# A change to a kernel

A Trainium2 kernel in raw Bass. Each change is traced through the code before it is run; then its result is given, and at the end why.

## The inputs

From the reference program:

~~~python
kernel_name = 'mk_prb_d1_jaxref_r8_7e50cd'
~~~

The reference program's inputs, by name, type and shape:

~~~text
L0_attn_hidden_states: float32 [2, 1024, 512]
L0_attn_scales_q: float32 [4, 4096]
L0_attn_scales_k: float32 [4, 1024]
L0_attn_scales_v: float32 [4, 1024]
L0_attn_scales_o: float32 [32, 512]
L0_attn_qw_q: int32 [512, 4096]
L0_attn_qw_k: int32 [512, 1024]
L0_attn_qw_v: int32 [512, 1024]
L0_attn_qw_o: int32 [4096, 512]
L0_ffn_W_base: float32 [512, 512]
L0_ffn_b_base: float32 [512]
L0_ffn_W_router: float32 [8, 512]
L0_ffn_A_stack: float32 [8, 16, 512]
L0_ffn_B_stack: float32 [8, 512, 16]
~~~

## The kernel

This version passes the check below. Parts that the changes do not touch are left out, as marked.

~~~python
import concourse.bass as bass
from concourse import mybir
from contextlib import ExitStack
import numpy as np
P = 128
BATCH, TOKENS, HID = 2, 1024, 512
NT = TOKENS // P
KT = HID // P
HALF = 512
NKV, REP = 8, 4
NEXP, RANK = 8, 16
ER = NEXP * RANK
AR = ER + NEXP
ZERO = 8.0
EPS = 1e-5
# ... lines 16 to 21 stand in the diff
INPUTS = ["k", "q0", "v", "q1", "q2", "q3"]
PREPARED = ["o0", "o1", "q0", "k", "v", "o2", "o3", "q1", "q2", "q3"]
# ... lines 24 to 37 left out
def unit(u, last):
    parts, tail = fillers(u, last)
    steps = [("turn_v", u, 0), ("turn_v", u, 1)]
    for h in range(REP):
        for c, pattern in ((0, EARLY), (1, LATE if h + 1 < REP else LAST)):
# ... lines 43 to 51 left out
            for letter in pattern.split():
                if of[letter]:
                    steps.append(of[letter].pop(0))
            assert not any(of.values()), (h, c, of)
# ... lines 56 to 75 stand in the diff
    for u in range(UNITS):
        order[u] = [(u, w) if w[0] == "o" else (u + 1, w) for w in PREPARED if w[0] == "o" or u + 1 < UNITS]
    return order
def length(step):
# ... lines 80 to 86 stand in the diff
        if s[0] == "scores":
# ... lines 88 to 97 left out
def behind(steps, us, *kinds):
    at = begins(steps)
    due, n = [[] for _ in at], 0
    for k, s in enumerate(steps):
        if s[0] in kinds:
            while n < len(steps) and at[n] < at[k] + length(s) + us:
                n += 1
            due[n].append(s)
    return due
def weights_due(steps, us):
# ... lines 108 to 121 stand in the diff
            n = 1 if s[3] < 4 else 2
        elif s[0] in size:
# ... lines 124 to 127 left out
            at = 0
# ... lines 129 to 135 stand in the diff
    def new(self, sem, value):
        if value <= self.known.get(sem.num, 0):
            return False
        self.known[sem.num] = value
        return True
def build_program(nc, x, scales_q, scales_k, scales_v, scales_o, qw_q, qw_k, qw_v, qw_o,
# ... lines 142 to 144 left out
    ALU, ACT, AX = mybir.AluOpType, mybir.ActivationFunctionType, mybir.AxisListType
    STEPS = tensor_order()
    PLACES = ring_places(STEPS)
# ... lines 148 to 157 stand in the diff
    weight_number = {uw: n for n, uw in enumerate(uw for of in weight_order().values() for uw in of)}
# ... lines 159 to 161 left out
    with ctx:
        def sb(name, shape, dt=f32):
            return ctx.enter_context(nc.sbuf_tensor(name, shape, dt))
        def sem(name):
            return ctx.enter_context(nc.semaphore(name))
        xnT_high = sb("xnT_high", [P, KT, TOKENS], f32r)
        xnT_low = sb("xnT_low", [P, KT, TOKENS], f32r)
        Y = sb("Y", [P, NT, HID])
# ... lines 170 to 177 left out
        prob_at = [P * i * (i + 1) // 2 for i in range(NT + 1)]
        probs = sb("probs", [P, prob_at[NT]])
        PT_high = sb("PT_high", [P, TURNS, HALF], f32r)
        PT_low = sb("PT_low", [P, TURNS, HALF], f32r)
        ctx_high = sb("ctx_high", [P, REP, TOKENS], f32r)
# ... lines 183 to 190 stand in the diff
        ctx_f = sb("ctx_f", [P, HALF])
        ident = sb("ident", [P, P])
        mask_row = sb("mask_row", [P, TOKENS], bf16)
        ones_r = sb("ones_r", [1, P], f32r)
# ... lines 195 to 197 left out
        stats = sb("stats", [P, NT, 6])
        mv = sb("mv", [P, NT, 2])
        var = sb("var", [P, NT])
        rstd = sb("rstd", [P, NT])
        newton = sb("newton", [P, NT])
        ids = sb("ids", [P, NEXP])
        route = sb("route", [P, 4, NT, NEXP])
        best = sb("best", [P, NT, 8])
# ... lines 206 to 226 stand in the diff
        o_full = sem("o_full")
        negmax_ready = sem("negmax_ready")
        pt_low = sem("pt_low")
        ring_read = sem("ring_read")
        rinv_ready = sem("rinv_ready")
        ctx_made = sem("ctx_made")
# ... lines 233 to 237 left out
        rope_terms = sem("rope_terms")
        rope_sum = sem("rope_sum")
        rope_done = sem("rope_done")
        ctx_done = sem("ctx_done")
        w_done = sem("w_done")
# ... lines 243 to 252 stand in the diff
        sqrt_done = sem("sqrt_done")
        xn_ready = sem("xn_ready")
        logits_ready = sem("logits_ready")
        route_exp = sem("route_exp")
        hidden_ready = sem("hidden_ready")
        stored = sem("stored")
        dve_own = sem("dve_own")
        pool_own = sem("pool_own")
        def weight_source(u, w):
# ... lines 262 to 265 left out
            q, s, rep, h = columns[w]
# ... lines 267 to 272 stand in the diff
            at, n, _ = PLACES[step]
            return ring[:, at, :] if n == 1 else ring[:, at:at + n, :]
# ... lines 275 to 294 left out
        x_tiles = x.rearrange("b (t p) h -> b p t h", p=P)
# ... lines 296 to 300 left out
        def _(sp):
            seen = Seen()
            def load_weight(u, w):
                n = weight_number[u, w]
                if n >= 2:
                    if seen.new(w_done, n - 1):
                        sp.wait_ge(w_done, n - 1)
                src, scales = weight_source(u, w)
                dst, sdst = raw[:, n % 2, :], scl[:, n % 2, :]
                if w[0] != "o":
                    dst = dst.rearrange("p (k n) -> p k n", k=KT)
                    sdst = sdst.rearrange("p (k n) -> p k n", k=KT)
                sp.dma_start(dst, src).then_inc(w_loaded[n % 2], 16)
                sp.dma_start(sdst, scales).then_inc(w_loaded[n % 2], 16)
# ... lines 315 to 323 left out
            def load_sums(u, h, c):
                n = head_number[u, h, c]
                if seen.new(r_stored, 16 * n):
                    sp.wait_ge(r_stored, 16 * n)
                if n > 1:
                    if seen.new(ctx_made, n - 1):
                        sp.wait_ge(ctx_made, n - 1)
# ... lines 331 to 357 stand in the diff
                        store_sums(u, h, c)
# ... lines 359 to 363 left out
                for _, u, p, t in outputs[n]:
# ... lines 365 to 371 stand in the diff
        def _(pool):
            seen = Seen()
            own_count = [0]
            def own(instruction):
                instruction.then_inc(pool_own, 1)
                own_count[0] += 1
                if seen.new(pool_own, own_count[0]):
                    pool.wait_ge(pool_own, own_count[0])
            def scale_weight(u, w):
                n = weight_number[u, w]
                if seen.new(w_loaded[n % 2], 32 * (n // 2 + 1)):
                    pool.wait_ge(w_loaded[n % 2], 32 * (n // 2 + 1))
                as_float = raw[:, n % 2, :].bitcast(f32)
                own(nc.gpsimd.tensor_scalar(as_float, raw[:, n % 2, :], -ZERO, 1.0, ALU.add, ALU.mult))
                own(nc.gpsimd.tensor_tensor(out=scl[:, n % 2, :], in0=as_float, in1=scl[:, n % 2, :], op=ALU.mult))
            def split_weight(u, w):
                n, slot = weight_number[u, w], WEIGHTS.index(w)
# ... lines 389 to 394 stand in the diff
                    pool.wait_ge(rope_terms, n)
                nc.gpsimd.tensor_tensor(out=rope_a[:, n % 2, :], in0=rope_a[:, n % 2, :], in1=rope_b[:, n % 2, :],
                                        op=ALU.add).then_inc(rope_sum, 1)
# ... lines 398 to 404 left out
            def context_low(u, h, c):
                if seen.new(ctx_high_done, head_number[u, h, c]):
                    pool.wait_ge(ctx_high_done, head_number[u, h, c])
                nc.gpsimd.tensor_tensor(out=ctx_low[:, h, half(c)], in0=ctx_f[:, :],
                                        in1=ctx_high[:, h, half(c)].bitcast(f32),
                                        op=ALU.subtract).then_inc(ctx_done, 1)
# ... lines 411 to 419 stand in the diff
                        rope_low(u, w, c)
# ... lines 421 to 426 stand in the diff
                for u, w in splits[n]:
# ... lines 428 to 431 left out
        def _(act):
# ... lines 433 to 465 stand in the diff
                copy(dst, src).then_inc(pt_high, 1)
# ... lines 467 to 478 left out
            def rope_high(u, w, c):
# ... lines 480 to 482 left out
                copy((K_high if w == "k" else Q_high)[:, half(c)], rope_a[:, n % 2, :]).then_inc(rope_high_done, 1)
            def context_high(u, h, c):
                if seen.new(ctx_made, head_number[u, h, c]):
                    act.wait_ge(ctx_made, head_number[u, h, c])
# ... lines 487 to 499 stand in the diff
                    if w == "v":
# ... lines 501 to 503 left out
                        rope_high(u, w, c)
# ... lines 505 to 515 stand in the diff
            own_count = [0]
            def own(instruction):
                instruction.then_inc(dve_own, 1)
# ... lines 519 to 584 stand in the diff
            def over_tiles(ap):
# ... lines 586 to 593 stand in the diff
                for t in range(NT):
                    last = nc.vector.max(best[:, t, :], route[:, 1, t, :])
# ... lines 596 to 602 left out
                for n in range(2):
# ... lines 604 to 606 left out
                    own(nc.vector.tensor_tensor(out=one_hot, in0=over_tiles(ids[:, :]),
                                                in1=by_tile(best_id[:, :, n]), op=ALU.is_equal))
# ... lines 609 to 624 stand in the diff
                if seen.new(ring_full, ring_number[step]):
                    dve.wait_ge(ring_full, ring_number[step])
# ... lines 627 to 632 stand in the diff
                nc.vector.tensor_tensor(out=b[64:128, :], in0=ps[0:64, :], in1=sin_sb[0:64, half(c)],
                                        op=ALU.mult).then_inc(rope_terms, 1)
# ... lines 635 to 651 left out
            def norm(u, h, c):
# ... lines 653 to 661 left out
                nc.vector.tensor_tensor(out=ctx_f[:, :].rearrange("p (t q) -> p t q", t=4), in0=tiles,
                                        in1=R_sb[:, :].rearrange("p (q t) -> p t q", t=4),
                                        op=ALU.mult).then_inc(ctx_made, 1)
            def add(u, p, t):
# ... lines 666 to 681 stand in the diff
                    if s[0] == "turn_x" and s[2] + 2 < NT:
# ... lines 683 to 691 left out
                for kind, u, *of in others[n]:
                    if kind == "output":
                        add(u, *of)
# ... lines 695 to 716 stand in the diff
            def product(dst, pairs, start=True, stop=True):
                terms = [t for (lh, ll), (rh, rl) in pairs for t in ((lh, rh), (lh, rl), (ll, rh))]
                for n, (lhs, rhs) in enumerate(terms):
                    mm = nc.tensor.matmul(dst, lhs, rhs, start=start and n == 0, stop=stop and n == len(terms) - 1)
                return mm
            def both(high, low, *at):
                return high[at], low[at]
            def lin(name, lo=0, hi=None):
                at, size = LIN[name]
                hi = size if hi is None else hi
                return lin_high[:, at + lo:at + hi], lin_low[:, at + lo:at + hi]
            def take_ring(step):
                for before in PLACES[step][2]:
# ... lines 730 to 737 left out
                    elif before[0] == "project":
# ... lines 739 to 746 stand in the diff
                if turn_number[step] > TURNS:
                    need = turn_number[step] - TURNS
                    if seen.new(pt_low, need):
                        pe.wait_ge(pt_low, need)
            def has_turned(*step):
# ... lines 752 to 799 stand in the diff
                    .then_inc(ring_full, 1)
# ... lines 801 to 838 left out
            def values(u, h, c, j):
                has_turned("turn", u, h, c, j)
                if j == 0:
                    has_turned("turn_v", u, 0)
                    has_turned("turn_v", u, 1)
                    n = head_number[u, h, c]
                    if n > 1:
                        if seen.new(ctx_made, n - 1):
                            pe.wait_ge(ctx_made, n - 1)
                last = j == 4 * c + 3
                at = slice(max(0, j - 4 * c) * P, HALF)
                mm = product(O_ps[:, at], [(both(V_high, V_low, slice(None), j),
                                            both(PT_high, PT_low, slice(None), j % TURNS, at))],
                             start=j == 0, stop=last)
                if last:
                    mm.then_inc(o_full, 1)
            def output(u, p, t):
# ... lines 856 to 865 left out
                product(place(step), [(both(ctx_high, ctx_low, slice(None), h, tile),
                                       both(W_high, W_low, slice(None), WEIGHTS.index(f"o{h}"))) for h in heads])\
# ... lines 868 to 882 stand in the diff
                    turn_v(*of)
# ... lines 884 to 913 left out
        "expert_ids": np.tile(np.arange(NEXP, dtype=np.float32), (P, 1)),
# ... lines 915 to 922 left out
~~~

## The check

Each version is built for the chip and then run in the instruction-level simulator with its race detector on. The run must end, and the outputs must be finite and agree with the reference within bounds. A version can fail by a data race, a semaphore race, a deadlock, NaN or inf, wrong values, a read of memory that it has not written, or a refusal by the build. The simulator fills memory that was never written with NaN and refuses most reads of bytes that still belong to an earlier tile. The race detector takes semaphore waits and drains, with what follows from them, as order. Queue order serves between TensorE's matmuls and transposes, except in the row-tile case below; on another engine it does not order a compute instruction's write after an earlier compute instruction's read, whatever the distance. It also counts as data races, when nothing orders them, two engines on one PSUM bank and 32-partition quadrant, reads included; two matmuls from different row tiles of one tiling mode into one bank and quadrant; and two Pool instructions in which different Q7 cores both read or both write the same 16 partitions, the cores being counted from each operand's start partition. A wait on an engine's compute instruction covers its earlier compute instructions. Most reads of SBUF or PSUM bytes last written under another tensor's name are refused, padding included.

## Change 1, to the kernel above

~~~diff
--- before.py
+++ after.py
@@ -16,6 +16,8 @@
 SCALING = 2.0
 MASKED = -3.0e38
 UNITS = BATCH * NKV
+STARTED = (1, 0)
+PARKED = STARTED[0]
 RING, TURNS = 4, 3
 WEIGHT_SPAN = 125.0
 WEIGHTS = ["k", "q0", "v", "q1", "q2", "q3", "o0", "o1", "o2", "o3"]
@@ -56,20 +58,20 @@
     return steps + tail
 def tensor_order():
     steps = []
-    for b in range(BATCH):
-        u = b * NKV
+    for b in STARTED:
         steps += [("turn_x", b, 0)]
         for t in range(NT):
             if t + 1 < NT:
                 steps.append(("turn_x", b, t + 1))
-            steps.append(("linear", b, t))
-        steps += [("project", u, "k", 0), ("project", u, "k", 1), ("project", u, "q0", 0), ("project", u, "q0", 1)]
-        steps += [("turn_hidden", b, 0), ("turn_hidden", b, 1)]
-        steps += [("lowrank", b, 0), ("lowrank", b, 1), ("project", u, "v", 0), ("project", u, "v", 1),
-                  ("lowrank", b, 2), ("lowrank", b, 3)]
-        steps += [("scores", u, 0, i) for i in range(4)]
-        for g in range(NKV):
-            steps += unit(u + g, g == NKV - 1)
+            steps.append(("lora_a", b, t))
+        steps += [("base", b, t) for t in range(4)] + [("turn_hidden", b, 0), ("turn_hidden", b, 1)]
+        steps += [("lora_b", b, t) for t in range(4)]
+        for t in range(4, NT):
+            steps += [("base", b, t), ("lora_b", b, t)]
+    steps += [("project", 0, w, c) for w in ("k", "q0", "v") for c in range(2)]
+    steps += [("scores", 0, 0, i) for i in range(4)]
+    for u in range(UNITS):
+        steps += unit(u, u == UNITS - 1)
     return steps
 def weight_order():
     order = {-1: [(0, w) for w in INPUTS]}
@@ -80,7 +82,7 @@
     kind = step[0]
     if kind == "scores":
         return 0.18 * (step[3] + 1)
-    return {"project": 2.8, "values": 0.7, "output": 1.4, "linear": 4.5, "lowrank": 1.4}.get(kind, 0.44)
+    return {"project": 2.8, "values": 0.7, "output": 1.4, "lora_a": 1.4, "base": 3.2, "lora_b": 0.7}.get(kind, 0.44)
 def begins(steps):
     at, t, rotated, acted = [], 0.0, {}, {}
     for s in steps:
@@ -108,14 +110,13 @@
     at = begins(steps)
     began = [at[steps.index(("turn_v", u, 0))] for u in range(UNITS)]
     due = [[] for _ in at]
-    for u in range(UNITS):
-        weights = weight_order()[u]
+    for u, weights in weight_order().items():
         for k, w in enumerate(weights):
-            t = began[u] + WEIGHT_SPAN * k / len(weights) + us
+            t = (began[u] if u >= 0 else 10.0) + WEIGHT_SPAN * k / len(PREPARED) + us
             due[sum(x < t for x in at[:-1])].append(w)
     return due
 def ring_places(steps):
-    size = {"project": 1, "output": 1, "linear": 2, "lowrank": 2}
+    size = {"project": 1, "output": 1, "lora_a": 1, "base": 1}
     held, places, at = [None] * RING, {}, 0
     for s in steps:
         if s[0] == "scores":
@@ -129,7 +130,7 @@
         places[s] = (at, n, [x for x in dict.fromkeys(held[at:at + n]) if x])
         held[at:at + n] = [s] * n
         at = (at + n) % RING
-    return places
+    return places | {s: places["base", *s[1:]] for s in steps if s[0] == "lora_b"}
 class Seen:
     def __init__(self):
         self.known = {}
@@ -148,10 +149,11 @@
     def numbers(*kinds):
         return {s: n + 1 for n, s in enumerate(s for s in STEPS if s[0] in kinds)}
     TURNED = ("turn", "turn_v", "turn_x", "turn_hidden")
-    ring_number = numbers("project", "scores", "output", "linear", "lowrank")
+    ring_number = numbers("project", "scores", "output", "lora_a", "lora_b")
     turn_number = numbers(*TURNED)
     score_number = {s[1:]: n for s, n in numbers("scores").items()}
-    read_number = numbers("output", "linear", "lowrank")
+    read_number = numbers("output", "lora_b")
+    a_number = numbers("lora_a")
     rope_number = {s[1:]: n + 1 for n, s in enumerate(s for s in STEPS if s[0] == "project" and s[2] != "v")}
     value_number = {s[1:]: n + 1 for n, s in enumerate(s for s in STEPS if s[0] == "project" and s[2] == "v")}
     head_number = {s[1:4]: n + 1 for n, s in enumerate(s for s in STEPS if s[0] == "values" and s[4] == 4 * s[3] + 3)}
@@ -183,8 +185,8 @@
         ctx_low = sb("ctx_low", [P, REP, TOKENS], f32r)
         cos_sb = sb("cos_sb", [P, TOKENS])
         sin_sb = sb("sin_sb", [P, TOKENS])
-        rope_a = sb("rope_a", [P, 2, HALF])
-        rope_b = sb("rope_b", [P, 2, HALF])
+        rope = sb("rope", [P, 4, HALF])
+        rope_a, rope_b = rope[:, 0:2, :], rope[:, 2:4, :]
         raw = sb("raw", [P, 2, HID], i32)
         scl = sb("scl", [P, 2, HID])
         R_sb = sb("R_sb", [P, HALF])
@@ -206,21 +208,24 @@
         best_at = sb("best_at", [P, NT, 8], u32)
         best_id = sb("best_id", [P, NT, 8])
         column = sb("column", [P, 2, NT])
-        router = sb("router", [P, NT, NEXP])
         lin_high = ctx_high[:, :, :].rearrange("p a b -> p (a b)")
         lin_low = ctx_low[:, :, :].rearrange("p a b -> p (a b)")
-        LIN = {"base": (0, KT * HID), "ar": (KT * HID, KT * AR), "b": (KT * HID + KT * AR, HID)}
+        LIN = {"ar": (0, KT * AR), "b": (KT * AR, HID), "base": (KT * AR + HID, KT * HID)}
         lin_bias = KT * HID + KT * AR + HID
         lin_raw = probs[:, 2 * HID:2 * HID + lin_bias]
         bias_raw = R_sb[0:1, :]
+        rows = (rope[:, :, :], probs[:, 2 * HID:6 * HID].rearrange("p (t h) -> p t h", t=4))
         xn = probs[:, 0:2 * HID].rearrange("p (n h) -> p n h", n=2)
-        hidden = probs[:, 3 * NT * P:4 * NT * P]
+        lora = probs[:, prob_at[NT] - NT * AR:].rearrange("p (t n) -> p t n", t=NT)
+        hidden, router = lora[:, :, 0:ER], lora[:, :, ER:AR]
         hT_high = PT_high[:, 0:2, :].rearrange("p a b -> p (a b)").rearrange("p (t n) -> p t n", t=NT)
         hT_low = PT_low[:, 0:2, :].rearrange("p a b -> p (a b)").rearrange("p (t n) -> p t n", t=NT)
         VT = probs[:, prob_at[4]:prob_at[4] + TOKENS]
         ring = ctx.enter_context(nc.psum_tensor("ring", [P, RING, HALF], f32))
         turned_ps = [ctx.enter_context(nc.psum_tensor(f"turned{n}", [P, HALF], f32)) for n in range(TURNS)]
         O_ps = ctx.enter_context(nc.psum_tensor("O_ps", [P, HALF], f32))
+        xn_parked = [nc.dram_tensor(f"xn_parked{n}", (P, KT, TOKENS), f32, kind="Internal").ap() for n in range(2)]
+        y_parked = nc.dram_tensor("y_parked", (P, NT, HID), f32, kind="Internal").ap()
         row_sums = nc.dram_tensor("row_sums", (4, HALF), f32, kind="Internal").ap()
         ring_full = sem("ring_full")
         turned = sem("turned")
@@ -243,10 +248,18 @@
         w_loaded = [sem(f"w_loaded{n}") for n in range(2)]
         r_stored = sem("r_stored")
         r_loaded = sem("r_loaded")
-        const_loaded = sem("const_loaded")
+        eye_loaded = sem("eye_loaded")
+        mask_loaded = sem("mask_loaded")
+        rope_loaded = sem("rope_loaded")
+        rows_loaded = [sem(f"rows_loaded{c}") for c in range(2)]
+        ids_loaded = sem("ids_loaded")
+        xn_put = [sem(f"xn_put{c}") for c in range(2)]
+        y_put = [sem(f"y_put{c}") for c in range(2)]
+        xn_back = [sem(f"xn_back{c}") for c in range(2)]
+        a_read = sem("a_read")
         consts_ready = sem("consts_ready")
-        x_loaded = sem("x_loaded")
-        lin_loaded = sem("lin_loaded")
+        y_loaded = [sem(f"y_loaded{c}") for c in range(2)]
+        lin_loaded = {name: sem(f"{name}_loaded") for name in (*LIN, "bias")}
         lin_high_done = sem("lin_high_done")
         lin_done = sem("lin_done")
         var_ready = sem("var_ready")
@@ -267,6 +280,8 @@
             at = slice((g * rep + h) * P, (g * rep + h + 1) * P)
             return (q.rearrange("(k p) n -> p k n", p=P)[:, :, at],
                     s.rearrange("(a k) n -> a k n", a=1)[:, :, at].to_broadcast([P, KT, P]))
+        def nth(b):
+            return STARTED.index(b)
         def half(c):
             return slice(c * HALF, (c + 1) * HALF)
         def place(step):
@@ -331,27 +346,51 @@
                 row = row_sums[n % 4].rearrange("(a n) -> a n", a=1)
                 sp.dma_start(R_sb[:, :], row.to_broadcast([P, HALF])).then_inc(r_loaded, 16)
             def load_x(b, c):
-                if b:
-                    if seen.new(stored, 16 * (2 * (b - 1) + c + 1)):
-                        sp.wait_ge(stored, 16 * (2 * (b - 1) + c + 1))
+                if b != PARKED:
+                    if seen.new(y_put[c], 16):
+                        sp.wait_ge(y_put[c], 16)
                 tiles = slice(4 * c, 4 * c + 4)
-                sp.dma_start(Y[:, tiles, :], x_tiles[b][:, tiles, :]).then_inc(x_loaded, 16)
+                sp.dma_start(Y[:, tiles, :], x_tiles[b][:, tiles, :]).then_inc(y_loaded[c], 16)
+            def load_rows(c):
+                if c:
+                    if seen.new(lin_done, 4):
+                        sp.wait_ge(lin_done, 4)
+                sp.dma_start(rows[c], x_tiles[STARTED[1]][:, 4 * c:4 * c + 4, :]).then_inc(rows_loaded[c], 16)
+            def park_xn(c):
+                need = turn_number["turn_x", PARKED, 4 * c + 3]
+                if seen.new(pt_low, need):
+                    sp.wait_ge(pt_low, need)
+                for dst, src in zip(xn_parked, (xnT_high, xnT_low)):
+                    sp.dma_start(dst[:, :, half(c)], src[:, :, half(c)].bitcast(f32)).then_inc(xn_put[c], 16)
+            def park_y(c):
+                need = read_number["lora_b", PARKED, 4 * c + 3]
+                if seen.new(ring_read, need):
+                    sp.wait_ge(ring_read, need)
+                tiles = slice(4 * c, 4 * c + 4)
+                sp.dma_start(y_parked[:, tiles, :], Y[:, tiles, :]).then_inc(y_put[c], 16)
+            def load_parked_y(c):
+                if seen.new(stored, 16 * (c + 1)):
+                    sp.wait_ge(stored, 16 * (c + 1))
+                tiles = slice(4 * c, 4 * c + 4)
+                sp.dma_start(Y[:, tiles, :], y_parked[:, tiles, :]).then_inc(y_loaded[c], 16)
             def store_y(b, c):
                 if seen.new(ring_read, last_add[b, c]):
                     sp.wait_ge(ring_read, last_add[b, c])
                 tiles = slice(4 * c, 4 * c + 4)
                 sp.dma_start(out_tiles[b][:, tiles, :], Y[:, tiles, :]).then_inc(stored, 16)
-            load_x(0, 0)
-            sp.dma_start(ident[:, :], eye).then_inc(const_loaded, 16)
-            load_x(0, 1)
-            for dst, src in ((ctx_f[:, 0:P], mask), (ids[:, :], expert_ids), (cos_sb[:, :], rope_cos),
-                             (sin_sb[:, :], rope_sin)):
-                sp.dma_start(dst, src).then_inc(const_loaded, 16)
+            load_x(PARKED, 0)
+            sp.dma_start(ident[:, :], eye).then_inc(eye_loaded, 16)
+            load_x(PARKED, 1)
+            load_rows(0)
+            sp.dma_start(ctx_f[:, 0:P], mask).then_inc(mask_loaded, 16)
+            sp.dma_start(ids[:, :], expert_ids).then_inc(ids_loaded, 16)
+            load_rows(1)
+            for dst, src in ((cos_sb[:, :], rope_cos), (sin_sb[:, :], rope_sin)):
+                sp.dma_start(dst, src).then_inc(rope_loaded, 16)
             weights, sums = weights_due(STEPS, -8.0), behind(STEPS, 1.0, "turn")
             sums_there = behind(STEPS, 4.0, "turn")
             outputs = behind(STEPS, 0.8, "output")
-            for u, w in weight_order()[-1]:
-                load_weight(u, w)
+            turned_now, linear = behind(STEPS, 1.5, "turn_x"), behind(STEPS, 0.8, "lora_b")
             for n in range(len(STEPS) + 1):
                 for _, u, h, c, j in sums[n]:
                     if j == 0:
@@ -365,7 +404,14 @@
                     if u % NKV == NKV - 1 and p == 1 and t % 4 == 3:
                         store_y(u // NKV, t // 4)
                         if u + 1 < UNITS:
-                            load_x((u + 1) // NKV, t // 4)
+                            load_parked_y(t // 4)
+                for _, b, t in turned_now[n]:
+                    if b == PARKED and t % 4 == 3:
+                        park_xn(t // 4)
+                for _, b, t in linear[n]:
+                    if b == PARKED and t % 4 == 3:
+                        park_y(t // 4)
+                        load_x(STARTED[1], t // 4)
             if seen.new(stored, 16 * 2 * BATCH):
                 sp.wait_ge(stored, 16 * 2 * BATCH)
         @block.gpsimd
@@ -389,6 +435,12 @@
                 own(nc.gpsimd.tensor_scalar(W_high[:, slot, :], scl[:, n % 2, :], 0.0, 1.0, ALU.add, ALU.mult))
                 nc.gpsimd.tensor_tensor(out=W_low[:, slot, :], in0=scl[:, n % 2, :],
                                         in1=W_high[:, slot, :].bitcast(f32), op=ALU.subtract).then_inc(w_done, 1)
+            def load_parked_xn(c):
+                need = ring_number["project", PARKED * NKV - 1, "q3", c]
+                if seen.new(ring_full, need):
+                    pool.wait_ge(ring_full, need)
+                for dst, src in zip((xnT_high, xnT_low), xn_parked):
+                    pool.dma_start(dst[:, :, half(c)], src[:, :, half(c)]).then_inc(xn_back[c], 16)
             def rope_add(u, w, c):
                 n = rope_number[u, w, c]
                 if seen.new(rope_terms, n):
@@ -411,9 +463,6 @@
             weights, splits = weights_due(STEPS, 0.0), weights_due(STEPS, 4.0)
             rotated, rotated_high = behind(STEPS, 2.6, "project"), behind(STEPS, 4.7, "project")
             divided = behind(STEPS, 1.9, "values")
-            for u, w in weight_order()[-1]:
-                scale_weight(u, w)
-                split_weight(u, w)
             for n in range(len(STEPS) + 1):
                 for _, u, w, c in rotated_high[n]:
                     if w != "v":
@@ -421,6 +470,8 @@
                 for _, u, w, c in rotated[n]:
                     if w != "v":
                         rope_add(u, w, c)
+                    if u == PARKED * NKV - 1 and w == "q3":
+                        load_parked_xn(c)
                 for _, u, h, c, j in divided[n]:
                     if j == 4 * c + 3:
                         context_low(u, h, c)
@@ -433,33 +484,44 @@
             seen = Seen()
             def copy(dst, src):
                 return nc.scalar.activation(dst, src, ACT.Copy)
-            def linear_weights(b):
-                if b:
-                    need = ring_number["output", b * NKV - 1, 1, NT - 1]
-                    if seen.new(ring_full, need):
-                        act.wait_ge(ring_full, need)
-                for name, src in (("base", w_base_t), ("ar", ar_t), ("b", b_t)):
+            def linear_weights():
+                for name, src in (("ar", ar_t), ("b", b_t), ("base", w_base_t)):
                     at, n = LIN[name]
                     dst = lin_raw[:, at:at + n]
                     if name != "b":
                         src, dst = src.rearrange("(k p) n -> p k n", p=P), dst.rearrange("p (k n) -> p k n", k=KT)
-                    act.dma_start(dst, src).then_inc(lin_loaded, 16)
-                act.dma_start(bias_raw, b_base).then_inc(lin_loaded, 16)
-                if seen.new(lin_loaded, 64 * (b + 1)):
-                    act.wait_ge(lin_loaded, 64 * (b + 1))
-                for at, size in LIN.values():
-                    copy(lin_high[:, at:at + size], lin_raw[:, at:at + size]).then_inc(lin_high_done, 1)
+                    act.dma_start(dst, src).then_inc(lin_loaded[name], 16)
+                act.dma_start(bias_raw, b_base).then_inc(lin_loaded["bias"], 16)
+            def linear_weight_high(name):
+                at, n = LIN[name]
+                if seen.new(lin_loaded[name], 16):
+                    act.wait_ge(lin_loaded[name], 16)
+                copy(lin_high[:, at:at + n], lin_raw[:, at:at + n]).then_inc(lin_high_done, 1)
+            def linear_bias_high():
+                if seen.new(lin_loaded["bias"], 16):
+                    act.wait_ge(lin_loaded["bias"], 16)
                 copy(lin_high[0:1, lin_bias:lin_bias + HID], bias_raw).then_inc(lin_high_done, 1)
             def root(b, c):
-                if seen.new(var_ready, 2 * b + c + 1):
-                    act.wait_ge(var_ready, 2 * b + c + 1)
+                n = 2 * nth(b) + c + 1
+                if seen.new(var_ready, n):
+                    act.wait_ge(var_ready, n)
                 tiles = slice(4 * c, 4 * c + 4)
                 nc.scalar.activation(rstd[:, tiles], var[:, tiles], ACT.Sqrt).then_inc(sqrt_done, 1)
+            def lora_read(b, t):
+                step = ("lora_a", b, t)
+                if seen.new(ring_full, ring_number[step]):
+                    act.wait_ge(ring_full, ring_number[step])
+                if seen.new(lin_done, 4):
+                    act.wait_ge(lin_done, 4)
+                copy(lora[:, t, :], place(step)[:, 0:AR]).then_inc(a_read, 1)
             def route_exps(b):
-                if seen.new(logits_ready, b + 1):
-                    act.wait_ge(logits_ready, b + 1)
+                if seen.new(logits_ready, nth(b) + 1):
+                    act.wait_ge(logits_ready, nth(b) + 1)
                 nc.scalar.activation(route[:, 1, :, :], route[:, 0, :, :], ACT.Exp).then_inc(route_exp, 1)
             def high(*step):
+                if step[0] == "turn_x" and step[1] != PARKED:
+                    if seen.new(xn_put[step[2] // 4], 32):
+                        act.wait_ge(xn_put[step[2] // 4], 32)
                 if seen.new(turned, turn_number[step]):
                     act.wait_ge(turned, turn_number[step])
                 dst, _, src = split_of(step)
@@ -487,13 +549,24 @@
                 copy(ctx_high[:, h, half(c)], ctx_f[:, :]).then_inc(ctx_high_done, 1)
             turned_now, scored = behind(STEPS, 0.1, *TURNED), behind(STEPS, 1.1, "scores")
             projected, rotated = behind(STEPS, 0.1, "project"), behind(STEPS, 4.0, "project")
-            divided, routed = behind(STEPS, 1.2, "values"), behind(STEPS, 0.2, "linear")
+            divided, low_rank = behind(STEPS, 1.2, "values"), behind(STEPS, 0.1, "lora_a")
+            linear_weights()
+            root(PARKED, 0)
+            linear_weight_high("ar")
+            root(PARKED, 1)
+            linear_weight_high("b")
+            linear_weight_high("base")
+            linear_bias_high()
             for n in range(len(STEPS) + 1):
-                for _, b, t in routed[n]:
+                for s in turned_now[n]:
+                    high(*s)
+                for _, b, t in low_rank[n]:
+                    lora_read(b, t)
                     if t == NT - 1:
                         route_exps(b)
-                for s in turned_now[n]:
-                    high(*s)
+                        if b == PARKED:
+                            root(STARTED[1], 0)
+                            root(STARTED[1], 1)
                 for _, u, h, i in scored[n]:
                     exps(u, h, i)
                 for _, u, w, c in projected[n]:
@@ -505,11 +578,6 @@
                 for _, u, h, c, j in divided[n]:
                     if j == 4 * c + 3:
                         context_high(u, h, c)
-                if n < len(STEPS) and STEPS[n][0] == "turn_x" and STEPS[n][2] == 0:
-                    b = STEPS[n][1]
-                    linear_weights(b)
-                    root(b, 0)
-                    root(b, 1)
         @block.vector
         def _(dve):
             seen = Seen()
@@ -519,66 +587,67 @@
                 own_count[0] += 1
                 if seen.new(dve_own, own_count[0]):
                     dve.wait_ge(dve_own, own_count[0])
-            def linear_weights_low(b):
-                done = 4 * b
-                for n, (at, size) in enumerate(LIN.values()):
-                    if seen.new(lin_high_done, done + n + 1):
-                        dve.wait_ge(lin_high_done, done + n + 1)
-                    nc.vector.tensor_tensor(out=lin_low[:, at:at + size], in0=lin_raw[:, at:at + size],
-                                            in1=lin_high[:, at:at + size].bitcast(f32), op=ALU.subtract)
-                if seen.new(lin_high_done, done + 4):
-                    dve.wait_ge(lin_high_done, done + 4)
+            def linear_weight_low(name):
+                n = list(LIN).index(name) + 1
+                at, size = LIN[name]
+                if seen.new(lin_high_done, n):
+                    dve.wait_ge(lin_high_done, n)
+                nc.vector.tensor_tensor(out=lin_low[:, at:at + size], in0=lin_raw[:, at:at + size],
+                                        in1=lin_high[:, at:at + size].bitcast(f32),
+                                        op=ALU.subtract).then_inc(lin_done, 1)
+            def linear_bias_low():
+                if seen.new(lin_high_done, 4):
+                    dve.wait_ge(lin_high_done, 4)
                 at = slice(lin_bias, lin_bias + HID)
                 nc.vector.tensor_tensor(out=lin_low[0:1, at], in0=bias_raw, in1=lin_high[0:1, at].bitcast(f32),
                                         op=ALU.subtract).then_inc(lin_done, 1)
+            def row_tile(b, t):
+                return Y[:, t, :] if b == PARKED else rows[t // 4][:, t % 4, :]
             def norm_stats(b, c):
-                if seen.new(x_loaded, 16 * (2 * b + c + 1)):
-                    dve.wait_ge(x_loaded, 16 * (2 * b + c + 1))
+                if b == PARKED:
+                    if seen.new(y_loaded[c], 16):
+                        dve.wait_ge(y_loaded[c], 16)
+                else:
+                    if seen.new(rows_loaded[c], 16):
+                        dve.wait_ge(rows_loaded[c], 16)
                 tiles = range(4 * c, 4 * c + 4)
                 cut = slice(4 * c, 4 * c + 4)
                 for t in tiles:
-                    last = nc.vector.bn_stats(stats[:, t, :], Y[:, t, :])
+                    last = nc.vector.bn_stats(stats[:, t, :], row_tile(b, t))
                 own(last)
                 for t in tiles:
                     last = nc.vector.bn_aggr(mv[:, t, :], stats[:, t, :])
                 own(last)
                 nc.vector.tensor_scalar_add(var[:, cut], mv[:, cut, 1], EPS).then_inc(var_ready, 1)
             def norm_scale(b, c):
+                n = 2 * nth(b) + c + 1
                 cut = slice(4 * c, 4 * c + 4)
-                if seen.new(sqrt_done, 2 * b + c + 1):
-                    dve.wait_ge(sqrt_done, 2 * b + c + 1)
+                if seen.new(sqrt_done, n):
+                    dve.wait_ge(sqrt_done, n)
                 own(nc.vector.reciprocal(rstd[:, cut], rstd[:, cut]))
                 own(nc.vector.tensor_tensor(out=newton[:, cut], in0=rstd[:, cut], in1=rstd[:, cut], op=ALU.mult))
                 own(nc.vector.tensor_tensor(out=newton[:, cut], in0=newton[:, cut], in1=var[:, cut], op=ALU.mult))
                 own(nc.vector.tensor_scalar(newton[:, cut], newton[:, cut], -0.5, 1.5, ALU.mult, ALU.add))
                 own(nc.vector.tensor_tensor(out=rstd[:, cut], in0=rstd[:, cut], in1=newton[:, cut], op=ALU.mult))
             def normalise(b, t):
-                if t >= 2:
-                    need = turn_number["turn_x", b, t - 2]
+                if nth(b) or t >= 2:
+                    need = turn_number["turn_x", b, t - 2] if t >= 2 else turn_number["turn_x", PARKED, NT - 2 + t]
                     if seen.new(turned, need):
                         dve.wait_ge(turned, need)
-                nc.vector.tensor_scalar(xn[:, t % 2, :], Y[:, t, :], mv[:, t, 0:1], rstd[:, t:t + 1],
+                nc.vector.tensor_scalar(xn[:, t % 2, :], row_tile(b, t), mv[:, t, 0:1], rstd[:, t:t + 1],
                                         ALU.subtract, ALU.mult).then_inc(xn_ready, 1)
             def low(*step):
                 if seen.new(pt_high, turn_number[step]):
                     dve.wait_ge(pt_high, turn_number[step])
                 high, dst, src = split_of(step)
                 nc.vector.tensor_tensor(out=dst, in0=src, in1=high.bitcast(f32), op=ALU.subtract).then_inc(pt_low, 1)
-            def linear_read(b, t):
-                step = ("linear", b, t)
-                if seen.new(ring_full, ring_number[step]):
-                    dve.wait_ge(ring_full, ring_number[step])
-                ps = place(step)
-                nc.vector.tensor_tensor(out=Y[:, t, :], in0=ps[:, 0, :], in1=Y[:, t, :], op=ALU.add)
-                nc.vector.tensor_copy(hidden[:, t * ER:(t + 1) * ER], ps[:, 1, 0:ER])
-                nc.vector.tensor_copy(router[:, t, :], ps[:, 1, ER:AR]).then_inc(ring_read, 1)
             def routing_logits(b):
                 logits = route[:, 0, :, :]
-                need = read_number["linear", b, NT - 1]
-                if seen.new(ring_read, need):
-                    dve.wait_ge(ring_read, need)
-                own(nc.vector.tensor_reduce(column[:, 0, :], router[:, :, :], op=ALU.max, axis=AX.X))
-                nc.vector.tensor_tensor(out=logits, in0=router[:, :, :], in1=by_tile(column[:, 0, :]),
+                need = a_number["lora_a", b, NT - 1]
+                if seen.new(a_read, need):
+                    dve.wait_ge(a_read, need)
+                own(nc.vector.tensor_reduce(column[:, 0, :], router, op=ALU.max, axis=AX.X))
+                nc.vector.tensor_tensor(out=logits, in0=router, in1=by_tile(column[:, 0, :]),
                                         op=ALU.subtract).then_inc(logits_ready, 1)
             def by_tile(ap):
                 return ap.unsqueeze(2).to_broadcast([P, NT, NEXP])
@@ -586,8 +655,10 @@
                 return ap.unsqueeze(1).to_broadcast([P, NT, NEXP])
             def routing(b):
                 probs_e, one_hot, combine = route[:, 1, :, :], route[:, 2, :, :], route[:, 3, :, :]
-                if seen.new(route_exp, b + 1):
-                    dve.wait_ge(route_exp, b + 1)
+                if seen.new(route_exp, nth(b) + 1):
+                    dve.wait_ge(route_exp, nth(b) + 1)
+                if seen.new(ids_loaded, 16):
+                    dve.wait_ge(ids_loaded, 16)
                 own(nc.vector.tensor_reduce(column[:, 0, :], probs_e, op=ALU.add, axis=AX.X))
                 own(nc.vector.reciprocal(column[:, 0, :], column[:, 0, :]))
                 own(nc.vector.tensor_tensor(out=probs_e, in0=probs_e, in1=by_tile(column[:, 0, :]), op=ALU.mult))
@@ -609,16 +680,18 @@
                     dst = combine if n == 0 else one_hot
                     own(nc.vector.tensor_tensor(out=dst, in0=one_hot, in1=by_tile(column[:, 1, :]), op=ALU.mult))
                 own(nc.vector.tensor_tensor(out=combine, in0=combine, in1=one_hot, op=ALU.add))
-                h = hidden.rearrange("p (e r) -> p e r", r=RANK)
-                nc.vector.tensor_tensor(
-                    out=h, in0=h, in1=combine.rearrange("p t e -> p (t e)").unsqueeze(2)
-                    .to_broadcast([P, NT * NEXP, RANK]), op=ALU.mult).then_inc(hidden_ready, 1)
-            def lowrank_read(b, n):
-                step = ("lowrank", b, n)
+                h = hidden.rearrange("p t (e r) -> p t e r", r=RANK)
+                nc.vector.tensor_tensor(out=h, in0=h, in1=combine.unsqueeze(3).to_broadcast([P, NT, NEXP, RANK]),
+                                        op=ALU.mult).then_inc(hidden_ready, 1)
+            def linear_read(b, t):
+                step = ("lora_b", b, t)
                 if seen.new(ring_full, ring_number[step]):
                     dve.wait_ge(ring_full, ring_number[step])
-                nc.vector.tensor_tensor(out=Y[:, 2 * n:2 * n + 2, :], in0=place(step),
-                                        in1=Y[:, 2 * n:2 * n + 2, :], op=ALU.add).then_inc(ring_read, 1)
+                if b != PARKED:
+                    if seen.new(y_loaded[t // 4], 32):
+                        dve.wait_ge(y_loaded[t // 4], 32)
+                nc.vector.tensor_tensor(out=Y[:, t, :], in0=place(step), in1=Y[:, t, :],
+                                        op=ALU.add).then_inc(ring_read, 1)
             def terms(u, w, c):
                 n = rope_number[u, w, c]
                 step = ("project", u, w, c)
@@ -627,6 +700,8 @@
                 if n > 2:
                     if seen.new(rope_done, n - 2):
                         dve.wait_ge(rope_done, n - 2)
+                if seen.new(rope_loaded, 32):
+                    dve.wait_ge(rope_loaded, 32)
                 ps, a, b = place(step), rope_a[:, n % 2, :], rope_b[:, n % 2, :]
                 nc.vector.tensor_tensor(out=a, in0=ps, in1=cos_sb[:, half(c)], op=ALU.mult)
                 nc.vector.tensor_tensor(out=b[0:64, :], in0=ps[64:128, :], in1=sin_sb[64:128, half(c)], op=ALU.mult)
@@ -666,16 +741,29 @@
                 step = ("output", u, p, t)
                 if seen.new(ring_full, ring_number[step]):
                     dve.wait_ge(ring_full, ring_number[step])
+                if u >= PARKED * NKV:
+                    if seen.new(y_loaded[t // 4], 48):
+                        dve.wait_ge(y_loaded[t // 4], 48)
                 nc.vector.tensor_tensor(out=Y[:, t, :], in0=place(step), in1=Y[:, t, :],
                                         op=ALU.add).then_inc(ring_read, 1)
-            if seen.new(const_loaded, 80):
-                dve.wait_ge(const_loaded, 80)
+            nc.vector.memset(ones_r[:, :].bitcast(f32), 1.0).then_inc(consts_ready, 1)
+            norm_stats(PARKED, 0)
+            norm_scale(PARKED, 0)
+            normalise(PARKED, 0)
+            normalise(PARKED, 1)
+            linear_weight_low("ar")
+            norm_stats(PARKED, 1)
+            norm_scale(PARKED, 1)
+            linear_weight_low("b")
+            linear_weight_low("base")
+            linear_bias_low()
             nc.vector.memset(mask_row[:, 0:TOKENS - P], 0.0)
+            if seen.new(mask_loaded, 16):
+                dve.wait_ge(mask_loaded, 16)
             nc.vector.tensor_copy(mask_row[:, TOKENS - P:TOKENS], ctx_f[:, 0:P])
-            nc.vector.memset(ones_r[:, :].bitcast(f32), 1.0).then_inc(consts_ready, 1)
             turned_now, scored = behind(STEPS, 0.8, *TURNED), behind(STEPS, 0.1, "scores")
             summed, finished = behind(STEPS, 0.9, "turn"), behind(STEPS, 0.3, "values")
-            others = behind(STEPS, 0.0, "project", "output", "linear", "lowrank")
+            others = behind(STEPS, 0.0, "project", "output", "lora_a", "lora_b")
             for n in range(len(STEPS) + 1):
                 for s in turned_now[n]:
                     low(*s)
@@ -695,22 +783,18 @@
                     elif kind == "project":
                         if of[0] != "v":
                             terms(u, *of)
-                    elif kind == "lowrank":
-                        lowrank_read(u, *of)
-                    else:
-                        linear_read(u, *of)
+                    elif kind == "lora_a":
                         if of[0] == NT - 1:
                             routing_logits(u)
                             routing(u)
-                if n < len(STEPS) and STEPS[n][0] == "turn_x" and STEPS[n][2] == 0:
-                    b = STEPS[n][1]
-                    norm_stats(b, 0)
-                    norm_scale(b, 0)
-                    normalise(b, 0)
-                    normalise(b, 1)
-                    norm_stats(b, 1)
-                    norm_scale(b, 1)
-                    linear_weights_low(b)
+                    else:
+                        linear_read(u, *of)
+                        if u == PARKED and of[0] in (3, 5):
+                            norm_stats(STARTED[1], of[0] // 4)
+                            norm_scale(STARTED[1], of[0] // 4)
+                        if u == PARKED and of[0] == 4:
+                            normalise(STARTED[1], 0)
+                            normalise(STARTED[1], 1)
         @block.tensor
         def _(pe):
             seen = Seen()
@@ -739,8 +823,11 @@
                         need = rope_number[before[1:]]
                         if seen.new(rope_terms, need):
                             pe.wait_ge(rope_terms, need)
+                    elif before[0] == "lora_a":
+                        if seen.new(a_read, a_number[before]):
+                            pe.wait_ge(a_read, a_number[before])
                     else:
-                        need = read_number[before]
+                        need = read_number["lora_b", *before[1:]] if before[0] == "base" else read_number[before]
                         if seen.new(ring_read, need):
                             pe.wait_ge(ring_read, need)
             def take_turned(step):
@@ -752,48 +839,54 @@
                 if seen.new(pt_low, turn_number[step]):
                     pe.wait_ge(pt_low, turn_number[step])
             def turn_x(b, t):
-                if seen.new(xn_ready, b * NT + t + 1):
-                    pe.wait_ge(xn_ready, b * NT + t + 1)
+                if seen.new(xn_ready, nth(b) * NT + t + 1):
+                    pe.wait_ge(xn_ready, nth(b) * NT + t + 1)
                 take_turned(("turn_x", b, t))
                 for k in range(KT):
                     mm = nc.tensor.transpose(turned_place(("turn_x", b, t))[:, k * P:(k + 1) * P],
                                              xn[:, t % 2, k * P:(k + 1) * P], ident[:, :])
                 mm.then_inc(turned, 1)
-            def linear(b, t):
-                step = ("linear", b, t)
+            def lora_a(b, t):
+                step = ("lora_a", b, t)
                 has_turned("turn_x", b, t)
-                if seen.new(lin_done, b + 1):
-                    pe.wait_ge(lin_done, b + 1)
+                if seen.new(lin_done, 1):
+                    pe.wait_ge(lin_done, 1)
                 take_ring(step)
-                ps, tile = place(step), slice(t * P, (t + 1) * P)
-                xk = [both(xnT_high, xnT_low, slice(None), k, tile) for k in range(KT)]
-                product(ps[:, 0, :], [(xk[k], lin("base", k * HID, (k + 1) * HID)) for k in range(KT)], stop=False)
+                tile = slice(t * P, (t + 1) * P)
+                product(place(step)[:, 0:AR], [(both(xnT_high, xnT_low, slice(None), k, tile),
+                                                lin("ar", k * AR, (k + 1) * AR)) for k in range(KT)])\
+                    .then_inc(ring_full, 1)
+            def base(b, t):
+                if seen.new(lin_done, 4):
+                    pe.wait_ge(lin_done, 4)
+                take_ring(("base", b, t))
+                ps, tile = place(("base", b, t)), slice(t * P, (t + 1) * P)
+                product(ps, [(both(xnT_high, xnT_low, slice(None), k, tile), lin("base", k * HID, (k + 1) * HID))
+                             for k in range(KT)], stop=False)
                 at = slice(lin_bias, lin_bias + HID)
-                nc.tensor.matmul(ps[:, 0, :], ones_r[:, :], lin_high[0:1, at], start=False, stop=False)
-                nc.tensor.matmul(ps[:, 0, :], ones_r[:, :], lin_low[0:1, at], start=False, stop=True)
-                product(ps[:, 1, 0:AR], [(xk[k], lin("ar", k * AR, (k + 1) * AR)) for k in range(KT)])\
+                nc.tensor.matmul(ps, ones_r[:, :], lin_high[0:1, at], start=False, stop=False)
+                nc.tensor.matmul(ps, ones_r[:, :], lin_low[0:1, at], start=False, stop=False)
+            def lora_b(b, t):
+                has_turned("turn_hidden", b, t // 4)
+                product(place(("lora_b", b, t)), [(both(hT_high, hT_low, slice(None), t), lin("b"))], start=False)\
                     .then_inc(ring_full, 1)
             def turn_hidden(b, n):
                 step = ("turn_hidden", b, n)
-                if seen.new(hidden_ready, b + 1):
-                    pe.wait_ge(hidden_ready, b + 1)
+                if seen.new(hidden_ready, nth(b) + 1):
+                    pe.wait_ge(hidden_ready, nth(b) + 1)
                 take_turned(step)
                 for t in range(4):
                     mm = nc.tensor.transpose(turned_place(step)[:, t * P:(t + 1) * P],
-                                             hidden[:, (4 * n + t) * ER:(4 * n + t + 1) * ER], ident[:, :])
+                                             hidden[:, 4 * n + t, :], ident[:, :])
                 mm.then_inc(turned, 1)
-            def lowrank(b, n):
-                step = ("lowrank", b, n)
-                has_turned("turn_hidden", b, n // 2)
-                take_ring(step)
-                for t in (2 * n, 2 * n + 1):
-                    mm = product(place(step)[:, t % 2, :], [(both(hT_high, hT_low, slice(None), t), lin("b"))])
-                mm.then_inc(ring_full, 1)
             def project(u, w, c):
                 step = ("project", u, w, c)
                 if seen.new(w_done, weight_number[u, w] + 1):
                     pe.wait_ge(w_done, weight_number[u, w] + 1)
                 take_ring(step)
+                if u >= PARKED * NKV:
+                    if seen.new(xn_back[c], 32):
+                        pe.wait_ge(xn_back[c], 32)
                 slot = WEIGHTS.index(w)
                 product(place(step), [(both(W_high, W_low, slice(None), slot, slice(k * P, (k + 1) * P)),
                                        both(xnT_high, xnT_low, slice(None), k, half(c))) for k in range(KT)])\
@@ -868,15 +961,19 @@
                     .then_inc(ring_full, 1)
             if seen.new(consts_ready, 1):
                 pe.wait_ge(consts_ready, 1)
+            if seen.new(eye_loaded, 16):
+                pe.wait_ge(eye_loaded, 16)
             for kind, *of in STEPS:
                 if kind == "turn_x":
                     turn_x(*of)
-                elif kind == "linear":
-                    linear(*of)
+                elif kind == "lora_a":
+                    lora_a(*of)
+                elif kind == "base":
+                    base(*of)
+                elif kind == "lora_b":
+                    lora_b(*of)
                 elif kind == "turn_hidden":
                     turn_hidden(*of)
-                elif kind == "lowrank":
-                    lowrank(*of)
                 elif kind == "project":
                     project(*of)
                 elif kind == "turn_v":
~~~

### Trace

1. The hunks, in order.
- Constants: `STARTED = (1, 0)`, `PARKED = 1`.
- `tensor_order`: both batches' linear phases run first, split into `lora_a`, `base`, `turn_hidden`, `lora_b`; then all units.
- `length`, `weights_due`, `ring_places`, number tables: new kinds; `lora_b` shares the ring slot of `base`.
- Buffers: `rope` [P,4,512] holds `rope_a`/`rope_b` and `rows[0]`; `rows[1]`, `lora`, `lin_raw` and `xn` lie in `probs`; DRAM `xn_parked`, `y_parked`.
- Semaphores: constants and loads split up; `a_read`, `xn_put`, `y_put`, `xn_back` are new.
- SP: row loads, parking and reloading of Y, start weights moved into the schedule.
- Pool: `load_parked_xn`.
- ACT: linear weights once, `lora_read`, `root` calls moved.
- DVE: prelude, `linear_read` on `lora_b`, stats of batch 0 issued inside the loop.
- PE: `lora_a`, `base`, `lora_b`, waits on `xn_back`.

2. Regions in `probs`. `AR` is 136, so `lin_bias` = 2048+544+512 = 3104 and `lin_raw` covers columns 1024..4128. `lora` starts at 4608-1088 = 3520, and `rows[1]` covers 1024..3072. Does `lora_read` overwrite raw base weights still being read? It waits `lin_done` 4, which follows DVE's four subtractions, the last of them behind `lin_high_done` 4. `load_rows(1)` has the same wait. `rows[1]` and `lora` do not meet. Closed.

3. Linear weights in `ctx_high`: 3104+512 = 3616 of 4096 columns. The later writer `context_high` waits `ctx_made`, which comes from DVE after the PE's `o_full`, and PE issues that after every `lora_b`. Closed by that chain.

4. `rows[0]` against `terms`, both on DVE: a read then a write, where queue order does not serve. `normalise(0, t)` increments `xn_ready`, PE's `turn_x` waits for it, and `terms` waits `ring_full` of a later project. That orders them.

5. The prelude, ACT against DVE. ACT: `linear_weights()`, `root(1,0)` waiting `var_ready` 1, high "ar", `root(1,1)` waiting `var_ready` 2, then high "b", "base", bias. DVE: `norm_stats(1,0)` gives `var_ready` 1; `norm_scale` waits `sqrt_done` 1; after `normalise` 0 and 1 it runs low "ar" on `lin_high_done` 1, which ACT gives before `root(1,1)`; then `norm_stats(1,1)` gives 2. The rest needs `lin_high_done` 2, 3, 4. No circle here. SP's first loads precede its `lin_done` wait.

6. The order in the first linear phase, batch 1. Steps: eight `turn_x` and eight `lora_a`, then `base` 0..3, `turn_hidden` 0 and 1, `lora_b` 0..3, then pairs for 4..7. `turn_number` of `("turn_hidden",1,0)` is 9, after eight `turn_x`. The slot of `base` is released by `read_number["lora_b", ...]`; `RING` is 4 and `base` 0..3 takes all four slots before the first `lora_b`. Base 0..3 wait only for earlier `lora_a` holders through `a_read`, so they can go on. `base` 4 waits for `lora_b` 0, already issued. The ring itself closes.

7. Stats of batch 0. DVE calls them in the `else` branch: `if u == PARKED and of[0] in (3, 5): norm_stats(STARTED[1], of[0] // 4)`. The kinds in `others` are project, output, `lora_a`, `lora_b`, so this branch is `lora_b`. Thus the third increment of `var_ready` follows `linear_read(1,3)`, and the fourth follows `linear_read(1,5)`. No other line increments `var_ready`.

8. The matching ACT calls stand under `low_rank[n]`: after `lora_read(1,7)` and `route_exps(1)` come `root(STARTED[1], 0)` and `root(STARTED[1], 1)`. With `nth(0)` = 1 the first has `n = 2 * nth(b) + c + 1` = 3, so ACT executes `act.wait_ge(var_ready, 3)`; the second waits for 4. Up to then DVE has given 2.

9. Can `var_ready` reach 3 while ACT stands there? DVE first executes `linear_read(1,3)`, which waits `ring_full` of `lora_b` 3. PE's `lora_b(1,3)`, and already `lora_b(1,0)`, starts with `has_turned("turn_hidden", b, t // 4)`, a wait for `pt_low` >= 9. DVE's `low` increments `pt_low` only after `pt_high` reaches 9, and `pt_high` is incremented by `copy(dst, src).then_inc(pt_high, 1)` in ACT's `high`. The question is therefore whether ACT issues `high("turn_hidden",1,0)` before those roots.

10. The placement by `behind`. For `lora_a` 7 the due index is the first step starting at or after its start + 1.4 + 0.1. With `base` at 3.2, `base` 0 starts at about +1.4 and `base` 1 at about +4.6, so the read is due at `base` 1. `turn_hidden` 0 starts four bases later, about +14.2, and its `high` is due beyond +14.7. Parts of `begins` are left out, but the margin is some 13; moving the two to the same index would need steps that take no time. Within one index `turned_now` precedes `low_rank`, yet the indices differ by several steps. So ACT's stream has both roots ahead of `high("turn_hidden",1,0)`.

11. Does the routing offer another way out? DVE at `lora_a` 7 does `routing_logits` on `a_read` 8 and `routing` on `route_exp` 1; ACT supplies both before the roots, so `hidden_ready` becomes 1. PE transposes hidden and `turned` reaches 9. The copy out of that PSUM bank then needs ACT, which waits for `var_ready` 3. DVE's `low` waits `pt_high` 9 and PE waits `pt_low` 9. The circle ACT → DVE → PE → DVE → ACT is complete. The Trainium skill's architecture page gives each engine its own instruction stream, meeting the others only through semaphores, and its PSUM page calls the ScalarE queue strict FIFO, so no later `high` overtakes the blocked root.

12. Remaining places, briefly. `load_parked_xn` is issued by Pool and takes float32 into float32r, which the skill's DMA page counts as a cast that only GpSimd may issue, so the engine is legal. `xn_put` counts 32 for two DMAs, and ACT waits 32 before batch 0 overwrites that half. `y_loaded` counts 16, 32, 48 per half, each load behind `y_put` or `stored`. `hT_high` is reused only behind the turns. None of these is reached in a bad state before the stall.

13. Weighing. The circle of steps 8 to 11 depends on fixed program order and exact counts, not on timing, and it arises in the first batch's linear phase. No race was found ahead of it. The forecast is that the instructions wait on each other for ever, with ACT held at `var_ready` 3.

Verdict before the run: it deadlocks (chance of passing: 3 in 100).

### Result

The version deadlocked.

~~~text
DeadlockException: Deadlock detected!
simulate(): machine quiescent with 68 timeline(s) still parked — deadlock:
  core 0 I-12252: parked on SemWait { wait: SyncWait { sync_type: semaphore, id: 104, ant_name: Some("pt_low"), wait_mode: sem_ge_imm, wait_value: Some(9), wait_reg: None }, receive_overhead_ns: 29 }
  core 0 I-12270: 
~~~

## Trying a fix

Steps 8 to 11 found it: PE's parked `pt_low` >= 9 is `has_turned("turn_hidden", 1, 0)`; the rest is cut. Batch 0's roots must follow both `turn_hidden` copies of `PARKED` and precede batch 0's first `turn_x` copy; moving them on ACT leaves DVE's `norm_stats` where the change put it.

~~~diff
--- before.py
+++ after.py
@@ -561,11 +561,11 @@
                 for s in turned_now[n]:
                     high(*s)
+                    if s == ("turn_hidden", PARKED, 1):
+                        root(STARTED[1], 0)
+                        root(STARTED[1], 1)
                 for _, b, t in low_rank[n]:
                     lora_read(b, t)
                     if t == NT - 1:
                         route_exps(b)
-                        if b == PARKED:
-                            root(STARTED[1], 0)
-                            root(STARTED[1], 1)
                 for _, u, h, i in scored[n]:
                     exps(u, h, i)
~~~

With both copies issued, DVE and PE reach `lora_b` 3 and 5 without further ACT work, so `var_ready` gets to 3 and 4, and `sqrt_done` 3 releases `norm_scale(0, 0)` in between. Counts and semaphores stay as they were. While ACT waits, its next due work is batch 0's `turn_x`, which comes later anyway. The main risk is a second fault in the parking, the reload or the unit 7 to 8 crossing, which the stall hid and left-out lines touch. Chance of passing: 77 in 100.

The patched version passed the check.

The run confirms that the circle is gone and that nothing behind it fails the check; the patched version was not run on a chip. It cures the fault and keeps the split phases, parking and `norm_stats` places. "precede batch 0's first `turn_x` copy" is too strict for `root(0, 1)`: `normalise(0, 0)` and `normalise(0, 1)` come at `linear_read(1, 4)`, so ACT could copy that turn first. "without further ACT work" holds only beyond the roots: DVE reaches `lora_b` 5 behind `norm_scale(0, 0)`, which needs `root(0, 0)`.

## Why change 1 failed

An engine that takes its work in order must not wait for an increment that depends on its own later work. This follows from the code's waits and the Trainium skill's strict FIFO queue for ScalarE. Before the change, both `root` calls stood at tile 0's `turn_x`, and so did the Vector engine's statistics, which needed no later turn. A chip would hang too (not run).

The trace in hindsight. The forecast was right, by the real cause. Steps 8 to 11 decided it. Step 12 is false where it says of `y_loaded` "each load behind `y_put` or `stored`": the first load of each half, `load_x(PARKED, c)`, waits for neither, and only the second and third do. Step 10 rested on `begins`, partly left out; the result bears its order out. Step 6's "wait only for earlier `lora_a` holders" is true of the ring slots alone: `base` also waits for `lin_done` 4. The pass of the patched version shows no further failure in the check; it does not prove the reasons that the other steps give.

To carry over. When a wait, or the work behind its increment, moves in program order, check for every engine that takes its work in order whether that increment depends on work that the same engine issues later.
